# A change to a kernel

A Trainium2 kernel in raw Bass. Each change is traced through the code before it is run; then its result is given, and at the end why.

## The inputs

The reference program's inputs, by name, type and shape:

~~~text
L0_attn_hidden_states: float32 [1, 2048, 512]
L0_attn_w_in: float32 [1284, 512]
L0_attn_conv_w: float32 [768, 4]
L0_attn_conv_b: float32 [768]
L0_attn_A_log: float32 [4]
L0_attn_D: float32 [4]
L0_attn_dt_bias: float32 [4]
L0_attn_w_out: float32 [512, 512]
L0_attn_ln1_w: float32 [512]
L0_attn_ln2_w: float32 [512]
L0_attn_gate_w: float32 [1792, 512]
L0_attn_up_w: float32 [1792, 512]
L0_attn_down_w: float32 [512, 1792]
L0_ffn_qweight: int32 [512, 512]
L0_ffn_scales: float32 [512, 8]
L0_ffn_zeros: float32 [512, 8]
L0_ffn_lora_A: float32 [16, 512]
L0_ffn_lora_B: float32 [512, 16]
L0_ffn_bias: float32 [512]
~~~

## The kernel

This version passes the check below. Parts that the changes do not touch are left out, as marked.

~~~python
from contextlib import ExitStack
import concourse.bass as bass
from concourse import mybir
ALU = mybir.AluOpType
ACT = mybir.ActivationFunctionType
F32 = mybir.dt.float32
F16 = mybir.dt.float16
BF16 = mybir.dt.bfloat16
I32 = mybir.dt.int32
AX_X = mybir.AxisListType.X
P = 128
EPS = 1e-5
ACT_SCALE = 2.0 ** 10
# ... lines 14 to 20 left out
class Index:
    def __init__(self, value, least):
        self.value, self.least = value, least
    def __mul__(self, k):
        return Index(self.value * k, self.least * k)
    def __add__(self, k):
        return Index(self.value + k, self.least + k)
def at(i):
    return i.value if isinstance(i, Index) else i
def after(eng, event, count):
    sem, start = event if isinstance(event, tuple) else (event, 0)
    if isinstance(count, Index):
        assert count.least + start > 0, (sem, count.least)
        eng.wait_ge(sem, count.value + start)
    elif count > 0:
        eng.wait_ge(sem, count + start)
def build(nc, x_in, w_in_t, conv_w, conv_b, a_log, d_skip, dt_bias, w_out_t, ln1_w, ln2_w,
          gate_t, up_t, down_t, q_t, scales_t, zeros_t, lora_a, lora_b_t, bias, out):
    T, DM = x_in.shape
    KB = DM // P
    NPROJ = w_in_t.shape[1]
    H = a_log.shape[1]
# ... lines 43 to 45 left out
    NTAP = conv_w.shape[1]
# ... lines 47 to 49 left out
    ST = 512
    NS = T // ST
    CH = ST // P
    NCH = T // P
    PAIR = 2 * P
# ... lines 55 to 58 left out
    with ctx:
        def sb(name, shape, dt=F32):
            return ctx.enter_context(nc.sbuf_tensor(name, shape, dt))
        def sem(name):
            return ctx.enter_context(nc.semaphore(name))
        w_ffn = [sb(f"w_ffn{p}", [P, KB, DM], F16) for p in range(2)]
        w_in = [sb(f"w_in{p}", [P, KB, NPROJ], F16) for p in range(2)]
        w_out = sb("w_out", [P, H, DM])
# ... lines 67 to 73 stand in the diff
        szs = stage[:, CB * ST:(CB + ZB) * ST].rearrange("p (h t) -> p h t", h=ZB)
        mA = [stage[:, 1024 * p:1024 * (p + 1)].bitcast(F16).rearrange("p (i t) -> p i t", i=NS) for p in range(2)]
        mB = [stage[:, 2048 + 512 * p:2560 + 512 * p].bitcast(F16).rearrange("p (i t) -> p i t", i=2) for p in range(2)]
# ... lines 77 to 86 stand in the diff
        n0 = sb("n0", [P, DM])
# ... lines 88 to 93 stand in the diff
        hist = sb("hist", [P, CB, NTAP - 1])
        th = sb("th", [P, 2, ST])
        tm = sb("tm", [P, 2, 2, P])
        Ld = sb("Ld", [P, H, P])
        S = sb("S", [P, 2, H, P])
# ... lines 99 to 117 stand in the diff
        hb = sb("hb", [P, DM])
        cw = sb("cw", [P, CB, NTAP])
# ... lines 120 to 145 left out
        r0 = sb("r0", [P, 1])
# ... lines 147 to 151 left out
        rr = sb("rr", [P, 1])
        ssq = sb("ssq", [P, 1])
        r2 = sb("r2", [P, 2])
# ... lines 155 to 163 left out
        PS = ctx.enter_context(nc.psum_tensor("PS", [P, 8, 512], F32))
        B_FO, B_WO, B_TA, B_TB, B_G, B_CS, B_YT, B_SS = range(8)
        W_IN_PIECES = (slice(DI, DI + 2 * P), slice(DI + 2 * P, NPROJ), slice(0, DI))
        LORA_BANKS = ((0, 1, 3), (4, 5, 6))
        PLACE = [0, 1] + [2 + 2 * h for h in range(H)]
        PLACE_Z = [3 + 2 * h for h in range(H)]
        def bank(b):
# ... lines 171 to 182 stand in the diff
        s_o = [sem(f"s_o{k}") for k in range(2)]
        e_const = sem("e_const"); e_lora = sem("e_lora"); e_prep = sem("e_prep")
        e_max = sem("e_max"); e_all = sem("e_all"); e_scale = sem("e_scale"); e_whi = sem("e_whi"); e_wlo = sem("e_wlo")
# ... lines 186 to 202 stand in the diff
            for n in STARTED[which]:
                eng.sem_inc(E[n], FIRST)
# ... lines 205 to 208 left out
        def _(sp_):
            def load_x(c, j):
                sp_.dma_start(x_t[:, j, :], x_in[bass.ds(at(c * P), P), :]).then_inc(s_x[j], 16)
# ... lines 212 to 217 left out
            sp_.dma_start(zt[0:NG, :], zeros_t).then_inc(s_la, 16)
            sp_.dma_start(sc[0:NG, :], scales_t).then_inc(s_la, 16)
            sp_.wait_ge(e_zerop, 2)
            sp_.dma_start(la[0:RANK, :], lora_a).then_inc(s_la, 16)
            sp_.dma_start(lb[0:RANK, :], lora_b_t).then_inc(s_la, 16)
# ... lines 223 to 240 left out
            def load_pair(p):
                cols = bass.ds(at(p * PAIR), PAIR)
# ... lines 243 to 264 left out
        def _(po):
            n_self = [0]
            def chain(ins):
                n_self[0] += 1
                ins.then_inc(e_pool, 1)
                po.wait_ge(e_pool, n_self[0])
# ... lines 271 to 275 left out
            def xb(c, j):
                after(po, W["n0"], c + 1)
                po.tensor_tensor(x_t[:, j, :], x_t[:, j, :], hb[:, :], ALU.add).then_inc(E["xb"], 1)
# ... lines 279 to 285 left out
                po.tensor_scalar(rt[:, 0:1], v, rN[:, j:j + 1], rN[:, j:j + 1], ALU.mult, ALU.mult).then_inc(E["lc"], 1)
                after(po, W["lc"], base + 2)
                apart(po)
                po.tensor_scalar(rt[:, 1:2], rt[:, 0:1], EPS, None, ALU.add).then_inc(E["lc"], 1)
# ... lines 290 to 293 left out
                po.tensor_tensor(rr[:, :], rN[:, j:j + 1], rt[:, 2:3], ALU.mult).then_inc(E["rr"], 1)
            def scan_help1(c, j):
                cols = slice(j * P, (j + 1) * P)
# ... lines 297 to 301 left out
            def rms2(c, j):
                after(po, W["sq"], c + 1)
                apart(po)
                po.tensor_scalar(rt[:, 3:4], ssq[:, :], 1.0 / DM, EPS, ALU.mult, ALU.add).then_inc(E["ms"], 1)
                after(po, W["ms"], c + 1)
                rsqrt(r2[:, j % 2:j % 2 + 1], rt[:, 3:4]).then_inc(E["r2"], 1)
                after(po, W["x2"], c + 1)
                po.tensor_tensor(chunk_of(xs, c), chunk_of(xs, c), x2[:, j % 2, :], ALU.add).then_inc(E["xsd"], 1)
            def resident_max(n):
                po.wait_ge(e_max, n + 1)
                po.partition_all_reduce(mxa[:, n:n + 1], mx[:, n:n + 1], P, bass.bass_isa.ReduceOp.max).then_inc(e_all, 1)
            def pair_max(p):
                after(po, W["mxb"], p + 1)
                apart(po)
                po.partition_all_reduce(mxa3[:, :], mx3[:, :], P, bass.bass_isa.ReduceOp.max).then_inc(E["alb"], 1)
            start(po, "gpsimd")
            po.memset(la[:, :], 0.0).then_inc(e_zerop, 1)
            po.memset(lb[:, :], 0.0).then_inc(e_zerop, 1)
# ... lines 320 to 322 left out
            chain(po.affine_select(out=sel[:, :, :], in_=sel[:, :, :], compare_op=ALU.is_ge, fill=0.0,
                                   base=GROUP - 1, pattern=[[-P, KB], [-1, P]], channel_multiplier=GROUP))
            po.sem_inc(e_sel, 1)
# ... lines 326 to 331 stand in the diff
            ln0(1, 1)
            chain(po.memset(tri[:, :], 1.0))
            chain(po.affine_select(out=tri[:, :], in_=tri[:, :], compare_op=ALU.is_ge, fill=0.0,
# ... lines 335 to 387 left out
            with po.Fori(0, NCH // 2) as reg:
                for k in range(2):
# ... lines 390 to 405 stand in the diff
                ac.activation(h2n[:, :], x2[:, j % 2, :], ACT.Copy, scale=r2[:, j % 2:j % 2 + 1]).then_inc(E["h2n"], 1)
            def square(c, j):
                after(ac, W["x2"], c + 1)
                ac.activation(junk[:, :], x2[:, j % 2, :], ACT.Square, accum_out=ssq[:, :]).then_inc(E["sq"], 1)
            def scan1(c, j):
# ... lines 411 to 413 left out
                ac.activation(tm[:, s, :, :], PS[:, B_TB, 0:2 * P].rearrange("p (a t) -> p a t", a=2), ACT.Copy).then_inc(E["bxc"], 1)
                after(ac, W["msk"], c + 1)
                ac.activation(dec[:, :], dec[:, :], ACT.Exp).then_inc(E["dcx"], 1)
                for h in range(H):
                    last = ac.activation(Ld[:, h, :], Ld[:, h, :], ACT.Exp, bias=ncs[:, j * H + h:j * H + h + 1])
                last.then_inc(E["lex"], 1)
# ... lines 420 to 424 left out
            def scan2(c, j):
                s = j % 2
                after(ac, W["wv"], c + 1)
                for h in range(H):
                    last = ac.activation(xds[:, s, h, :], tm[:, s, 0, :], ACT.Copy, scale=wv[:, s, h:h + 1])
                last.then_inc(E["xd"], 1)
            def hi_gu(x):
                for g in range(2):
                    last = ac.activation(w_gu[0][:, g, :, x * P:(x + 1) * P], raw_gu[:, g, :, x * P:(x + 1) * P], ACT.Copy, scale=sw3[:, g:g + 1])
# ... lines 434 to 438 left out
            def conv(i, b):
# ... lines 440 to 445 left out
                last = ac.activation(xbc[:, b, :], bank(B_G + PLACE[b] % 2), ACT.Identity, scale=cw[:, b, NTAP - 1:NTAP], bias=cb[:, b:b + 1])
                last.then_inc(E["cva"], 1)
                after(ac, W["cva"], i * CB + (b + 1))
                ac.activation(hist[:, b, :], pre[:, w, ST:], ACT.Copy).then_inc(E["hst"], 1)
# ... lines 450 to 453 left out
            def tanh_z(i, h):
                after(ac, W["slz"], i * ZB + h)
                after(ac, W["pi"], i * (CB + ZB) + (PLACE_Z[h] + 1))
                ac.activation(th[:, 1, :], bank(B_CS), ACT.Tanh, scale=d_ih[:, :]).then_inc(E["tnz"], 1)
            def win(i, scan):
# ... lines 459 to 468 stand in the diff
                    tanh_z(i, h)
                    tanh(i, 2 + h)
# ... lines 471 to 473 left out
            def w_in_hi(piece):
                for k in range(KB):
                    last = ac.activation(w_in[0][:, k, piece], raw_in[:, k, piece], ACT.Copy, scale=lsw[:, k:k + 1])
                last.then_inc(e_whi, 1)
            def body(i, nxt):
                if nxt:
# ... lines 480 to 502 stand in the diff
                if nxt:
                    win(i + 1, True)
                    begin_scan(n)
# ... lines 506 to 511 stand in the diff
                scan2(n, 0)
# ... lines 513 to 532 stand in the diff
            with ac.Fori(0, NS - 1) as reg:
                body(Index(reg, 0), True)
            body(NS - 1, False)
            def cut_b(p):
# ... lines 537 to 539 left out
                ac.activation(w_dn[0], raw_d[:, :, :], ACT.Copy, scale=sw3[:, 2:3]).then_inc(E["whb"], 1)
            def step(p, k):
# ... lines 542 to 544 left out
                ac.activation(gt[:, k % 2, :], bank(2 * (k % 2)), ACT.Tanh, scale=dgh[:, :]).then_inc(E["tnb"], 1)
                after(ac, W["pr"], s + 1)
                if k >= NS:
# ... lines 548 to 550 left out
                    dst = mB[0][:, i % 2, :]
                else:
                    dst = mA[0][:, k, :]
                ac.activation(dst, gp[:, k % 2, :], ACT.Copy).then_inc(E["hib"], 1)
# ... lines 555 to 562 left out
            with ac.Fori(1, NP - 1) as reg:
# ... lines 564 to 577 stand in the diff
            def chain(ins):
                n_self[0] += 1
                ins.then_inc(e_dve, 1)
                ve.wait_ge(e_dve, n_self[0])
# ... lines 582 to 586 left out
            ve.memset(zt[:, :], 0.0).then_inc(e_zero, 1)
            ve.memset(sc[:, :], 0.0).then_inc(e_zero, 1)
# ... lines 589 to 601 left out
            def prep0(c, j):
                after(ve, s_x[j], (c * 1 + (CH - j)) * (16 // CH))
# ... lines 604 to 610 stand in the diff
                ve.wait_ge(s_q[k], 16)
                ve.wait_ge(e_lora, k + 1)
                chain(ve.tensor_tensor(wf[:, k, :], q_raw[:, k, :], bank(z), ALU.subtract))
                chain(ve.tensor_tensor(wf[:, k, :], wf[:, k, :], bank(s_), ALU.mult))
                ve.scalar_tensor_tensor(wf[:, k, :], bank(l), LORA_SCALE, wf[:, k, :], ALU.mult, ALU.add).then_inc(e_wf, 1)
                ve.wait_ge(e_wf, k + 1)
# ... lines 617 to 623 stand in the diff
                chain(ve.tensor_scalar(d_f[:, :], pw[:, 0:1], 0.5 * 2.0 ** -W_TOP / ACT_SCALE, None, ALU.mult))
            def ffn_lo():
                for k in range(KB):
                    ve.wait_ge(e_whi, k + 1)
                    ve.scalar_tensor_tensor(w_ffn[1][:, k, :], wf[:, k, :], sw[:, 0:1], w_ffn[0][:, k, :],
                                            ALU.mult, ALU.subtract).then_inc(e_wlo, 1)
# ... lines 630 to 646 left out
            def w_in_lo(n):
                ve.wait_ge(e_whi, KB + n + 1)
                piece = W_IN_PIECES[n]
                for k in range(KB):
# ... lines 651 to 668 stand in the diff
                link(ve.scalar_tensor_tensor(chunk_of(xs, c), bank(b), d_f[:, :], x_t[:, j, :], ALU.mult, ALU.add),
                     E["x1"], c + 1)
# ... lines 671 to 677 stand in the diff
                after(ve, W["Sm"], c)
# ... lines 679 to 684 left out
            def scan1(c, j):
# ... lines 686 to 689 left out
                for h in range(H):
                    last = ve.scalar_tensor_tensor(S[:, s, h, :], heads(B_G)[:, h, :], dt[:, j * H + h:j * H + h + 1], Ld[:, h, :],
                                                   ALU.mult, ALU.mult)
                last.then_inc(E["Sm"], 1)
            def gated(c, j):
                cols = slice(j * P, (j + 1) * P)
                after(ve, W["yt"], c + 1)
                ve.scalar_tensor_tensor(szs[:, :, cols], heads(B_YT), d_ih[:, :], szs[:, :, cols], ALU.mult, ALU.mult).then_inc(E["y"], 1)
            def advance(c, j):
# ... lines 699 to 701 left out
                for h in range(H):
                    last = ve.scalar_tensor_tensor(state[:, h, :], state[:, h, :], g_last[:, s, h:h + 1], heads(B_SS)[:, h, :],
                                                   ALU.mult, ALU.add)
                last.then_inc(E["stt"], 1)
            def renorm(c, j):
                after(ve, W["x2"], c)
                ve.tensor_scalar(n1[:, :], chunk_of(xs, c), muC[:, j:j + 1], rC[:, j:j + 1], ALU.subtract, ALU.mult).then_inc(E["n1"], 1)
# ... lines 709 to 712 left out
                ve.tensor_tensor(x2[:, j % 2, :], n1[:, :], bank(B_WO), ALU.add).then_inc(E["x2"], 1)
            def taps(i, b):
# ... lines 715 to 717 left out
                for k in range(NTAP - 1):
                    ins = ve.scalar_tensor_tensor(xbc[:, b, :], pre[:, w, k:k + ST], cw[:, b, k:k + 1], xbc[:, b, :],
# ... lines 720 to 762 left out
            def softplus(i):
# ... lines 764 to 768 left out
                v, m, u, s1, s2, q = (sp[:, k, :] for k in range(6))
# ... lines 770 to 808 left out
                link(ve.tensor_copy(rC[:, :], rN[:, :]), E["mrc"], i + 1)
# ... lines 810 to 813 left out
            def body(i, nxt):
# ... lines 815 to 817 left out
                for j in range(CH):
                    c = i * CH + j
                    if j == 0:
# ... lines 821 to 865 stand in the diff
                    if not nxt and j == 2:
# ... lines 867 to 872 left out
                else:
                    lo2(c)
            prep0(0, 0)
# ... lines 876 to 912 stand in the diff
            win(0, False)
# ... lines 914 to 922 left out
            def step(p, k):
# ... lines 924 to 927 left out
                ve.scalar_tensor_tensor(gp[:, w, :], gt[:, w, :], GATED_SCALE, bank(2 * w + 1), ALU.mult, ALU.mult).then_inc(E["pr"], 1)
                after(ve, W["hib"], s + 1)
                hi, lo_ = (mB[0][:, k % 2, :], mB[1][:, k % 2, :]) if k >= NS else (mA[0][:, k, :], mA[1][:, k, :])
                ve.tensor_tensor(lo_, gp[:, w, :], hi, ALU.subtract).then_inc(E["lob"], 1)
            def down(p, i):
                for t in range(CH):
                    after(ve, W["d"], p * (NS * CH) + (i * CH + t + 1))
                    c = i * CH + t
                    ve.scalar_tensor_tensor(xs[:, c, :], bank(4 + t), d_d[:, :], xs[:, c, :], ALU.mult, ALU.add).then_inc(E["dev"], 1)
            def pair(p, nxt):
                descale(p)
                for k in range(2 * NS):
# ... lines 940 to 950 left out
                    if nxt and k == 2 * NS - 2:
# ... lines 952 to 957 stand in the diff
                stats(chunk_of(xs, c), mvN[:, k, :], st6[:, k, :], E["c_st"], c * 2, E["c_ve"])
            def c_norm(c, k):
                after(ve, W["c_r"], c + 1)
                after(ve, W["c_t"], c + -1)
# ... lines 962 to 968 stand in the diff
                after(ve, s_o[k], (c + (2 - k)) * 8)
                ve.scalar_tensor_tensor(o_t[k], bank(2 + k), d_f[:, :], chunk_of(xs, c), ALU.mult, ALU.add).then_inc(E["c_o"], 1)
# ... lines 971 to 976 left out
                c_stats(2, 0)
# ... lines 978 to 987 stand in the diff
            pair(0, True)
            with ve.Fori(1, NP - 1) as reg:
# ... lines 990 to 996 left out
            for c in range(NCH - 3, NCH + 1):
                c_step(c, c % 2, left=NCH - c)
# ... lines 999 to 1007 stand in the diff
                for n, (k, a, b) in enumerate(todo):
                    ins = pe.matmul(out_, lhs(a, b, k), rhs(a, b, k), start=first and n == 0, stop=last and n == len(todo) - 1)
                return ins
            def ffn_parts(k):
# ... lines 1012 to 1014 left out
                pe.matmul(bank(z), sel[:, k, :], zt[:, :], start=True, stop=True)
# ... lines 1016 to 1045 stand in the diff
                    elif q == 1:
                        after(pe, W["gl"], i * CH)
# ... lines 1048 to 1052 left out
                        after(pe, W["slz"], i * ZB + (q // 2 - 1))
                    else:
# ... lines 1055 to 1067 stand in the diff
                after(pe, W["y"], i * CH)
                pe.matmul(PS[:, B_YT, 0:NT], tri[:, :], dA[:, :], start=True, stop=True).then_inc(E["csm"], 1)
            def s1(c, i, j):
                cols = slice(j * P, (j + 1) * P)
                if j == 0:
# ... lines 1073 to 1081 stand in the diff
                if j == 0:
                    after(pe, W["slz"], (i + 1) * ZB)
                else:
                    after(pe, W["gl"], c)
                for h in range(H):
                    n = j * H + h
                    last = pe.matmul(heads(B_CS)[:, h, :], dA[:, n:n + 1].broadcast_to([P, P]), tri[:, :], start=True, stop=True)
                last.then_inc(E["cs"], 1)
            def s1_bc(c, i, j):
                cols = slice(j * P, (j + 1) * P)
                if j == 0:
                    after(pe, W["sl"], (i + 1) * CB)
                else:
                    after(pe, W["Sm"], c)
                pe.matmul(heads(B_G), xbc[:, 1, cols], xbc[:, 2:CB, cols], start=True, stop=True).then_inc(E["g"], 1)
            def s2_diag(c, j):
                s = j % 2
                cols = slice(j * P, (j + 1) * P)
                after(pe, W["Sd"], c + 1)
                after(pe, W["bxc"], c + 1)
                after(pe, W["y"], c)
                pe.matmul(heads(B_YT), tm[:, s, 0, :], S[:, s, :, :], start=True, stop=False)
            def s2_state(c, j):
                s = j % 2
                cols = slice(j * P, (j + 1) * P)
                after(pe, W["cp"], c + 1)
                after(pe, W["stt"], c)
                for h in range(H):
                    last = pe.matmul(heads(B_YT)[:, h, :], state[:, h, :], xbc[:, 2 + h, cols], start=False, stop=h == H - 1)
                last.then_inc(E["yt"], 1)
                after(pe, W["xd"], c + 1)
                pe.matmul(heads(B_SS), tm[:, s, 1, :], xds[:, s, :, :], start=True, stop=True).then_inc(E["ss"], 1)
            def w(c, j, with_t1):
                after(pe, W["y"], c + 1)
                after(pe, W["x2"], c)
                for h in range(H):
                    if with_t1 and h == H // 2:
                        t1(c + CH, j)
                    last = pe.matmul(bank(B_WO), szs[:, h, j * P:(j + 1) * P], w_out[:, h, :], start=h == 0, stop=h == H - 1)
                last.then_inc(E["wo"], 1)
            def body(i, nxt):
                if nxt:
# ... lines 1124 to 1154 stand in the diff
                    s1_bc(n, i + 1, 0)
            def keep_warm():
                for _ in range(N_WARM):
                    pe.matmul(bank(B_SS), junk[:, 0:P], junk[:, :], start=True, stop=True)
# ... lines 1159 to 1179 stand in the diff
            pe.wait_ge(e_sel, 1)
            ffn_parts(0)
# ... lines 1182 to 1208 left out
            def gate_up(p, k):
# ... lines 1210 to 1216 left out
                for g in range(2):
                    last = product(bank(2 * (k % 2) + g), lambda a, b, kb: w_gu[b][:, g, kb, x * P:(x + 1) * P],
                                   lambda a, b, kb: h2T[a][:, kb, i * ST:(i + 1) * ST], KB)
                last.then_inc(E["gu"], 1)
            def down(p, i):
# ... lines 1222 to 1224 left out
                for t in range(CH):
                    n = p * (NS * CH) + (i * CH + t)
                    after(pe, W["dev"], n + -(CH - 1))
                    cols = slice(t * P, (t + 1) * P)
                    product(bank(4 + t), lambda a, b, kb: (mA[a][:, i, cols] if kb == 0 else mB[a][:, i % 2, cols]),
                            lambda a, b, kb: w_dn[b][:, kb, :], 2).then_inc(E["d"], 1)
            def pair(p, first=False, last=False):
# ... lines 1232 to 1238 stand in the diff
                    gate_up(p, k)
                if last:
                    after(pe, W["pr"], NP * 2 * NS - 1)
                    c_t(0, 0)
                    c_t(1, 1)
# ... lines 1244 to 1256 stand in the diff
            with pe.Fori(1, NP - 1) as reg:
                pair(Index(reg, 1))
# ... lines 1259 to 1308 left out
~~~

## The check

Each version is built for the chip and then run in the instruction-level simulator with its race detector on. The run must end, and the outputs must be finite and agree with the reference within bounds. A version can fail by a data race, a semaphore race, a deadlock, NaN or inf, wrong values, a read of memory that it has not written, or a refusal by the build. The simulator fills memory that was never written with NaN and refuses most reads of bytes that still belong to an earlier tile.

## Change 1, to the kernel above

~~~diff
--- before.py
+++ after.py
@@ -67,7 +67,8 @@
         raw_gu = sb("raw_gu", [P, 2, KB, PAIR])
         raw_d = sb("raw_d", [P, 2, DM])
         xs = sb("xs", [P, NCH, DM])
-        h2T = [sb(f"h2T{p}", [P, KB, T], F16) for p in range(2)]
+        h2 = sb("h2", [P, 2, KB, T], F16)
+        h2T = [h2[:, p, :, :] for p in range(2)]
         stage = sb("stage", [P, KB * NPROJ])
         raw_in = stage[:, :].rearrange("p (k n) -> p k n", k=KB)
         xbc = stage[:, 0:CB * ST].rearrange("p (b t) -> p b t", b=CB)
@@ -77,10 +78,9 @@
         gt = stage[:, 3072:4096].rearrange("p (i t) -> p i t", i=2)
         gp = stage[:, 4096:5120].rearrange("p (i t) -> p i t", i=2)
         half = sb("half", [P, 2 * (2 * KB * P + KB * ST)], F16)
-        nT = [[half[:, (2 * s + p) * KB * P:(2 * s + p + 1) * KB * P].rearrange("p (k t) -> p k t", k=KB)
-               for p in range(2)] for s in range(2)]
-        hT = [half[:, 4 * KB * P + p * KB * ST:4 * KB * P + (p + 1) * KB * ST].rearrange("p (k t) -> p k t", k=KB)
-              for p in range(2)]
+        nT = [half[:, 2 * s * KB * P:2 * (s + 1) * KB * P].rearrange("p (a k t) -> p a k t", a=2, k=KB)
+              for s in range(2)]
+        hT = half[:, 4 * KB * P:4 * KB * P + 2 * KB * ST].rearrange("p (a k t) -> p a k t", a=2, k=KB)
         w_gu = [half[:, 2048 * p:2048 * (p + 1)].rearrange("p (g k n) -> p g k n", g=2, k=KB) for p in range(2)]
         w_dn = [half[:, 4096 + 1024 * p:5120 + 1024 * p].rearrange("p (b n) -> p b n", b=2) for p in range(2)]
         x_t = sb("x_t", [P, CH, DM])
@@ -88,6 +88,7 @@
         hn = sb("hn", [P, DM])
         h2n = sb("h2n", [P, DM])
         n1 = sb("n1", [P, DM])
+        n0_p, hn_p, h2n_p = (sb(name, [P, 2, DM], F16) for name in ("n0_p", "hn_p", "h2n_p"))
         x2 = sb("x2", [P, 2, DM])
         junk = sb("junk", [P, DM], BF16)
         pre = sb("pre", [P, 2, ST + NTAP - 1])
@@ -99,19 +100,18 @@
         ecs = sb("ecs", [P, H, P])
         xds = sb("xds", [P, 2, H, P])
         state = sb("state", [P, H, P])
-        q_raw = h2T[0][:, :, :].rearrange("p k t -> p (k t)").bitcast(I32)[:, 0:KB * DM].rearrange("p (k n) -> p k n", k=KB)
-        wf = h2T[1][:, :, :].rearrange("p k t -> p (k t)").bitcast(F32)[:, KB * DM:2 * KB * DM].rearrange("p (k n) -> p k n", k=KB)
+        early = h2[:, :, :, :].rearrange("p a k t -> p (a k t)")
+        q_raw = early.bitcast(I32)[:, 0:KB * DM].rearrange("p (k n) -> p k n", k=KB)
+        wf = early.bitcast(F32)[:, KB * DM:2 * KB * DM].rearrange("p (k n) -> p k n", k=KB)
         NG = zeros_t.shape[0]
-        zt = sb("zt", [P, DM])
-        sc = sb("sc", [P, DM])
-        sel = sb("sel", [P, KB, P])
-        la = sb("la", [P, DM])
-        lb = sb("lb", [P, DM])
-        cT = [[x_t[:, s, p * 256:(p + 1) * 256].bitcast(F16).rearrange("p (k t) -> p k t", k=KB)
-               for p in range(2)] for s in range(2)]
+        zt, sc, la, lb = (early.bitcast(F32)[:, (2 * KB + n) * DM:(2 * KB + n + 1) * DM] for n in range(4))
+        sel = early.bitcast(F32)[:, (2 * KB + 4) * DM:(2 * KB + 4) * DM + KB * P].rearrange("p (k r) -> p k r", k=KB)
+        cT = [x_t[:, s, :].bitcast(F16).rearrange("p (a k t) -> p a k t", a=2, k=KB) for s in range(2)]
         o_t = [x_t[:, 2 + s, :] for s in range(2)]
         c_n = [n0, hn]
+        c_np = [n0_p, hn_p]
         ident = sb("ident", [P, P])
+        ident16 = sb("ident16", [P, P], F16)
         tri = sb("tri", [P, P])
         mask = sb("mask", [P, P])
         d_diag = sb("d_diag", [P, H, P])
@@ -171,12 +171,12 @@
             return PS[:, b, :]
         def heads(b):
             return PS[:, b, :].rearrange("p (h q) -> p h q", h=H)
-        def blocks(b):
-            return PS[:, b, :].rearrange("p (k t) -> p k t", k=KB)
+        def parts(b):
+            return PS[:, b, :].bitcast(F16).rearrange("p (a k t) -> p a k t", a=2, k=KB)
         def chunk_of(t, c):
             return t[:, bass.ds(at(c), 1), :].rearrange("p o n -> p (o n)")
         def tokens_of(t, c):
-            return t[:, :, bass.ds(at(c * P), P)]
+            return t[:, :, :, bass.ds(at(c * P), P)]
         s_x = [sem(f"s_x{j}") for j in range(CH)]
         s_q = [sem(f"s_q{k}") for k in range(KB)]; s_la = sem("s_la"); s_small = sem("s_small")
         s_win = [sem(f"s_win{k}") for k in range(KB)]; s_wout = sem("s_wout"); s_raw = sem("s_raw")
@@ -186,17 +186,17 @@
         e_id = sem("e_id"); e_zero = sem("e_zero"); e_zerop = sem("e_zerop")
         e_aexp = sem("e_aexp"); e_sel = sem("e_sel"); e_wf = sem("e_wf"); e_dve = sem("e_dve"); e_pool = sem("e_pool")
         spare = {n: sem("e_spare_" + n) for n in ("vector", "gpsimd")}
-        names = ("st0 ve0 r0 n0 xb t0 hi0 lo0 f x1 st1 ve1 lc rr hn t1 hi1 lo1 mrc "
+        names = ("st0 ve0 r0 n0 xb hi0 lo0 t0 tc0 f x1 st1 ve1 lc rr hn hi1 lo1 t1 tc1 mrc "
                  "pi cva hst tapx tap tnh sl tnz slz dtm spx dtp spu dta csm ncs "
                  "bx bxc cs msk lex dcx wv ecs gl g Sm Sd cp xd yt y ss stt "
-                 "n1 wo x2 sq ms r2 h2n t2 hi2 lo2 xsd").split()
+                 "n1 wo x2 sq ms r2 h2n hi2 lo2 t2 tc2 xsd").split()
         E = {n: sem("e_" + n) for n in names}
         for n in "gu tnb vb pr hib lob d dev wa wb whb fdx mxb alb scx scb dsx dsc".split():
             E[n] = sem("b_" + n)
-        for n in "ve r n t hi lo f xb o st".split():
+        for n in "ve r n hi lo t tc f xb o st".split():
             E["c_" + n] = sem("c_" + n)
         FIRST = 2
-        STARTED = {"vector": "x2 y stt lo2 Sm c_o".split(), "gpsimd": ["xsd"], "scalar": [],
+        STARTED = {"vector": "x2 y stt Sm c_o".split(), "gpsimd": ["xsd"], "scalar": ["tc2"],
                    "tensor": "yt ss t2".split()}
         W = {n: (s, FIRST if any(n in of for of in STARTED.values()) else 0) for n, s in E.items()}
         def start(eng, which):
@@ -326,6 +326,7 @@
             chain(po.memset(ident[:, :], 0.0))
             chain(po.affine_select(out=ident[:, :], in_=ident[:, :], compare_op=ALU.not_equal, fill=1.0,
                                    base=0, pattern=[[-1, P]], channel_multiplier=1))
+            chain(po.tensor_copy(ident16[:, :], ident[:, :]))
             chain(po.memset(mhalf[:, :], -0.5))
             po.sem_inc(e_id, 1)
             ln0(0, 0)
@@ -390,16 +391,29 @@
                     c_norm(Index(reg, 0) * 2 + k, k)
         @block.scalar
         def _(ac):
+            start(ac, "scalar")
             def hi0(c, j):
+                after(ac, W["n0"], c + 1)
+                after(ac, W["t0"], c)
+                ac.activation(n0_p[:, 0, :], n0[:, :], ACT.Copy, scale=ACT_SCALE).then_inc(E["hi0"], 1)
+            def tc0(c, j):
                 after(ac, W["t0"], c + 1)
                 after(ac, W["f"], c + -1)
-                ac.activation(nT[j % 2][0], blocks(B_TA), ACT.Copy, scale=ACT_SCALE).then_inc(E["hi0"], 1)
-            def hi1(c, j, b=B_TA):
+                ac.activation(nT[j % 2], parts(B_TA), ACT.Copy).then_inc(E["tc0"], 1)
+            def hi1(c, j):
+                after(ac, W["hn"], c + 1)
+                after(ac, W["t1"], c)
+                ac.activation(hn_p[:, 0, :], hn[:, :], ACT.Copy, scale=ACT_SCALE).then_inc(E["hi1"], 1)
+            def tc1(c, j, b=B_TA):
                 after(ac, W["t1"], c + 1)
-                ac.activation(hT[0][:, :, j * P:(j + 1) * P], blocks(b), ACT.Copy, scale=ACT_SCALE).then_inc(E["hi1"], 1)
+                ac.activation(hT[:, :, :, j * P:(j + 1) * P], parts(b), ACT.Copy).then_inc(E["tc1"], 1)
             def hi2(c):
+                after(ac, W["h2n"], c + 1)
+                after(ac, W["t2"], c)
+                ac.activation(h2n_p[:, 0, :], h2n[:, :], ACT.Copy, scale=ACT_SCALE).then_inc(E["hi2"], 1)
+            def tc2(c):
                 after(ac, W["t2"], c + 1)
-                ac.activation(tokens_of(h2T[0], c), blocks(B_TB), ACT.Copy, scale=ACT_SCALE).then_inc(E["hi2"], 1)
+                ac.activation(tokens_of(h2, c), parts(B_TB), ACT.Copy).then_inc(E["tc2"], 1)
             def norm2(c, j):
                 after(ac, W["r2"], c + 1)
                 after(ac, W["t2"], c)
@@ -459,10 +473,11 @@
                 conv(i, 0)
                 if scan:
                     norm2(i * CH + -1, CH - 1)
+                    hi2(i * CH + -1)
                 conv(i, 1)
                 tanh(i, 0)
                 if scan:
-                    hi2(i * CH + -1)
+                    tc2(i * CH + -1)
                 tanh(i, 1)
                 for h in range(H):
                     conv(i, 2 + h)
@@ -480,23 +495,35 @@
                     n = (i + 1) * CH
                 for j in range(CH):
                     c = i * CH + j
-                    if nxt and j:
-                        hi1(n + (j - 1), j - 1)
+                    if nxt and j == 0:
+                        hi0(n, 0)
+                    if nxt and j == 1:
+                        hi1(n, 0)
+                    if nxt and 0 < j < CH - 1:
+                        hi0(n + (j + 1), j + 1)
                     if j:
                         norm2(c + -1, j - 1)
+                    if nxt and j == 1:
+                        tc1(n, 0)
                     if j < CH - 1:
                         scan1(c + 1, j + 1)
-                    if nxt and j == 0:
-                        hi0(n, 0)
+                    if j:
+                        hi2(c + -1)
                     if j < CH - 1:
                         scan_exp(c + 1, j + 1)
                         scan2(c + 1, j + 1)
-                    if nxt and j < CH - 1:
-                        hi0(n + (j + 1), j + 1)
+                    if nxt and j == 0:
+                        tc0(n, 0)
+                        hi0(n + 1, 1)
+                        tc0(n + 1, 1)
+                    if nxt and 0 < j < CH - 1:
+                        tc0(n + (j + 1), j + 1)
+                    if nxt and j:
+                        hi1(n + j, j)
                     if j:
-                        hi2(c + -1)
-                    if nxt and j == CH - 1:
-                        hi1(n + j, j)
+                        tc2(c + -1)
+                    if nxt and j:
+                        tc1(n + j, j)
                     square(c, j)
                     if not nxt and j == 2:
                         cut_a(0)
@@ -506,6 +533,7 @@
                 else:
                     norm2(c, CH - 1)
                     hi2(c)
+                    tc2(c)
             def begin_scan(n):
                 scan1(n, 0)
                 scan_exp(n, 0)
@@ -513,20 +541,28 @@
             hi0(0, 0)
             ac.wait_ge(s_small, 16 * 8)
             ac.activation(a_neg[:, :], al[:, :], ACT.Exp).then_inc(e_aexp, 1)
+            tc0(0, 0)
             hi0(1, 1)
+            tc0(1, 1)
             ac.wait_ge(e_scale, 1)
             for k in range(KB):
                 ac.activation(w_ffn[0][:, k, :], wf[:, k, :], ACT.Copy, scale=sw[:, 0:1]).then_inc(e_whi, 1)
             hi0(2, 2)
-            hi1(0, 0, B_TB)
+            tc0(2, 2)
             hi0(3, 3)
-            hi1(1, 1, B_TB)
+            hi1(0, 0)
+            tc0(3, 3)
+            tc1(0, 0, B_TB)
+            hi1(1, 1)
+            tc1(1, 1, B_TB)
             ac.wait_ge(e_scale, 2)
             w_in_hi(W_IN_PIECES[0])
-            hi1(2, 2, B_TB)
+            hi1(2, 2)
+            tc1(2, 2, B_TB)
             w_in_hi(W_IN_PIECES[1])
+            hi1(3, 3)
+            tc1(3, 3, B_TB)
             w_in_hi(W_IN_PIECES[2])
-            hi1(3, 3, B_TB)
             ac.wait_ge(e_wlo, KB + len(W_IN_PIECES))
             win(0, False)
             begin_scan(0)
@@ -564,14 +600,21 @@
                 pair(Index(reg, 1), True)
             pair(NP - 1, False)
             def c_hi(c, k):
+                after(ac, W["c_n"], c + 1)
+                after(ac, W["c_t"], c + -1)
+                ac.activation(c_np[k][:, 0, :], c_n[k][:, :], ACT.Copy, scale=ACT_SCALE).then_inc(E["c_hi"], 1)
+            def c_tc(c, k):
                 after(ac, W["c_t"], c + 1)
                 after(ac, W["c_f"], c + -1)
-                ac.activation(cT[k][0], blocks(k), ACT.Copy, scale=ACT_SCALE).then_inc(E["c_hi"], 1)
+                ac.activation(cT[k], parts(k), ACT.Copy).then_inc(E["c_tc"], 1)
             c_hi(0, 0)
             c_hi(1, 1)
+            c_tc(0, 0)
+            c_tc(1, 1)
             with ac.Fori(1, NCH // 2) as reg:
                 for k in range(2):
                     c_hi(Index(reg, 1) * 2 + k, k)
+                    c_tc(Index(reg, 1) * 2 + k, k)
         @block.vector
         def _(ve):
             n_self = [0]
@@ -604,7 +647,7 @@
                 stats(x_t[:, j, :], mv0[:, :], st6[:, 0, :], E["st0"], c * 2, E["ve0"])
             def norm0(c, j):
                 after(ve, W["r0"], c + 1)
-                after(ve, W["t0"], c)
+                after(ve, W["lo0"], c)
                 ve.tensor_scalar(n0[:, :], x_t[:, j, :], mv0[:, 0:1], r0[:, :], ALU.subtract, ALU.mult).then_inc(E["n0"], 1)
             def ffn_weight(k):
                 z, s_, l = LORA_BANKS[k % 2]
@@ -617,7 +660,7 @@
                 chain(ve.tensor_reduce(mxf[:, k:k + 1], wf[:, k, :], AX_X, ALU.max, apply_absolute_value=True))
             def ffn_scale():
                 ve.tensor_reduce(mx[:, 0:1], mxf[:, :], AX_X, ALU.max).then_inc(e_max, 1)
-                lo0(1, 1)
+                norm0(2, 2)
                 ve.wait_ge(e_all, 1)
                 power_of_two(pw[:, 0:1], sw[:, 0:1], mxa[:, 0:1], chain)
                 ve.sem_inc(e_scale, 1)
@@ -651,18 +694,17 @@
                     last = ve.scalar_tensor_tensor(w_in[1][:, k, piece], raw_in[:, k, piece], lsw[:, k:k + 1], w_in[0][:, k, piece],
                                                    ALU.mult, ALU.subtract)
                 last.then_inc(e_wlo, 1)
-            def lo(dst, src_bank, hi):
-                return ve.scalar_tensor_tensor(dst, blocks(src_bank), ACT_SCALE, hi, ALU.mult, ALU.subtract)
+            def lo(pair_, src):
+                return ve.scalar_tensor_tensor(pair_[:, 1, :], src[:, :], ACT_SCALE, pair_[:, 0, :], ALU.mult, ALU.subtract)
             def lo0(c, j):
                 after(ve, W["hi0"], c + 1)
-                lo(nT[j % 2][1], B_TA, nT[j % 2][0]).then_inc(E["lo0"], 1)
-            def lo1(c, j, b=B_TA):
+                lo(n0_p, n0).then_inc(E["lo0"], 1)
+            def lo1(c, j):
                 after(ve, W["hi1"], c + 1)
-                cols = slice(j * P, (j + 1) * P)
-                lo(hT[1][:, :, cols], b, hT[0][:, :, cols]).then_inc(E["lo1"], 1)
+                lo(hn_p, hn).then_inc(E["lo1"], 1)
             def lo2(c):
                 after(ve, W["hi2"], c + 1)
-                lo(tokens_of(h2T[1], c), B_TB, tokens_of(h2T[0], c)).then_inc(E["lo2"], 1)
+                lo(h2n_p, h2n).then_inc(E["lo2"], 1)
             def x1_stats(c, j, b=B_FO):
                 after(ve, W["f"], c + 1)
                 after(ve, W["xb"], c + 1)
@@ -671,7 +713,7 @@
                 stats(chunk_of(xs, c), mvN[:, j, :], st6[:, 1, :], E["st1"], c * 2, E["ve1"])
             def norm1(c, j):
                 after(ve, W["rr"], c + 1)
-                after(ve, W["t1"], c)
+                after(ve, W["lo1"], c)
                 ve.tensor_scalar(hn[:, :], chunk_of(xs, c), mvN[:, j, 0:1], rr[:, :], ALU.subtract, ALU.mult).then_inc(E["hn"], 1)
             def masked(c, j):
                 after(ve, W["cs"], c + 1)
@@ -821,45 +863,47 @@
                         masked(c + 1, 1)
                         if nxt:
                             norm0(n, 0)
-                            prep0(n + 1, 1)
                         weights(c + 1, 1)
                         if nxt:
                             lo0(n, 0)
+                            prep0(n + 1, 1)
+                        gated(c, 0)
+                        if nxt:
                             norm0(n + 1, 1)
-                        gated(c, 0)
                         advance(c, 0)
                         scan1(c + 1, 1)
                         if nxt:
+                            lo0(n + 1, 1)
                             prep0(n + 2, 2)
                         renorm(c, 0)
                         if nxt:
                             x1_stats(n, 0)
-                            lo0(n + 1, 1)
+                            norm0(n + 2, 2)
                     else:
+                        if nxt and j == 1:
+                            norm1(n, 0)
+                            lo1(n, 0)
+                        renorm(c, j)
+                        if nxt and j < CH - 1:
+                            lo0(n + (j + 1), j + 1)
+                        if nxt and j < CH - 2:
+                            prep0(n + (j + 2), j + 2)
                         if nxt:
-                            if j < CH - 1:
-                                norm0(n + (j + 1), j + 1)
-                            lo1(n + (j - 1), j - 1)
-                        renorm(c, j)
-                        if nxt:
-                            if j < CH - 2:
-                                prep0(n + (j + 2), j + 2)
                             x1_stats(n + j, j)
+                        if nxt and j < CH - 2:
+                            norm0(n + (j + 2), j + 2)
                         if j < CH - 1:
                             masked(c + 1, j + 1)
                             weights(c + 1, j + 1)
                         gated(c, j)
+                        if nxt:
+                            norm1(n + j, j)
                         advance(c, j)
+                        if nxt:
+                            lo1(n + j, j)
                         if j < CH - 1:
                             scan1(c + 1, j + 1)
-                        if nxt and j < CH - 1:
-                            lo0(n + (j + 1), j + 1)
-                    if nxt:
-                        norm1(n + j, j)
-                    if j:
                         lo2(c + -1)
-                    if nxt and j == CH - 1:
-                        lo1(n + j, j)
                     residual2(c, j)
                     if not nxt and j == 1:
                         fold(0)
@@ -876,37 +920,37 @@
             norm0(0, 0)
             prep0(1, 1)
             ffn_weight(0)
+            lo0(0, 0)
             ffn_weight(1)
             norm0(1, 1)
-            lo0(0, 0)
             prep0(2, 2)
             ffn_weight(2)
+            lo0(1, 1)
             ffn_weight(3)
             ffn_scale()
-            norm0(2, 2)
             ffn_lo()
             prep0(3, 3)
             w_in_max(0)
+            lo0(2, 2)
             x1_stats(0, 0, B_FO)
-            lo0(2, 2)
             norm0(3, 3)
             norm1(0, 0)
             w_in_max(1)
+            lo0(3, 3)
             x1_stats(1, 1, B_WO)
-            lo1(0, 0, B_TB)
-            lo0(3, 3)
+            lo1(0, 0)
             norm1(1, 1)
             w_in_max(2)
             x1_stats(2, 2, B_FO)
+            lo1(1, 1)
             w_in_max(3)
             w_in_scale()
-            lo1(1, 1, B_TB)
             norm1(2, 2)
             x1_stats(3, 3, B_WO)
             w_in_lo(0)
-            lo1(2, 2, B_TB)
+            lo1(2, 2)
             norm1(3, 3)
-            lo1(3, 3, B_TB)
+            lo1(3, 3)
             w_in_lo(1)
             w_in_lo(2)
             keep_stats(0)
@@ -952,6 +996,7 @@
                         cut_a(p + 1)
                 if not nxt:
                     c_lo(0, 0)
+                    c_lo(1, 1)
                 down(p, NS - 2)
                 down(p, NS - 1)
             def c_stats(c, k):
@@ -962,7 +1007,7 @@
                 ve.tensor_scalar(c_n[k][:, :], chunk_of(xs, c), mvN[:, k, 0:1], rN[:, k:k + 1], ALU.subtract, ALU.mult).then_inc(E["c_n"], 1)
             def c_lo(c, k):
                 after(ve, W["c_hi"], c + 1)
-                lo(cT[k][1], k, cT[k][0]).then_inc(E["c_lo"], 1)
+                lo(c_np[k], c_n[k]).then_inc(E["c_lo"], 1)
             def c_out(c, k):
                 after(ve, W["c_f"], c + 1)
                 after(ve, W["c_xb"], c + 1)
@@ -978,10 +1023,10 @@
             def c_step(c, k, first=False, left=NCH):
                 if left > 2:
                     c_norm(c + 2, k)
-                if left > 1:
-                    c_lo(c + 1, 1 - k)
                 if not first:
                     c_out(c + -1, 1 - k)
+                if left > 2:
+                    c_lo(c + 2, k)
                 if left > 3:
                     c_stats(c + 3, 1 - k)
             after(ve, W["xsd"], NCH)
@@ -999,9 +1044,10 @@
         @block.tensor
         def _(pe):
             start(pe, "tensor")
-            def transpose4(b, src):
-                for k in range(KB):
-                    last = pe.transpose(blocks(b)[:, k, :], src[:, k * P:(k + 1) * P], ident[:, :])
+            def transposes(b, src):
+                for a in range(2):
+                    for k in range(KB):
+                        last = pe.transpose(parts(b)[:, a, k, :], src[:, a, k * P:(k + 1) * P], ident16[:, :])
                 return last
             def product(out_, lhs, rhs, n_k, first=True, last=True):
                 todo = [(k, a, b) for k in range(n_k) for a, b in PARTS]
@@ -1016,30 +1062,31 @@
                 pe.matmul(bank(s_), sel[:, k, :], sc[:, :], start=True, stop=True)
                 pe.matmul(bank(l), la[:, k * P:(k + 1) * P], lb[:, :], start=True, stop=True).then_inc(e_lora, 1)
             def t0(c, j):
-                after(pe, W["n0"], c + 1)
+                after(pe, W["lo0"], c + 1)
                 if j == 1:
-                    after(pe, W["lo0"], c)
+                    after(pe, W["tc0"], c)
                 if j >= 2:
-                    after(pe, W["lo1"], c + -1)
-                transpose4(B_TA, n0).then_inc(E["t0"], 1)
+                    after(pe, W["tc1"], c + -1)
+                transposes(B_TA, n0_p).then_inc(E["t0"], 1)
             def f(c, j):
-                after(pe, W["lo0"], c + 1)
+                after(pe, W["tc0"], c + 1)
                 after(pe, W["x1"], c)
-                product(bank(B_FO), lambda a, b, k: nT[j % 2][a][:, k, :], lambda a, b, k: w_ffn[b][:, k, :], KB).then_inc(E["f"], 1)
+                product(bank(B_FO), lambda a, b, k: nT[j % 2][:, a, k, :], lambda a, b, k: w_ffn[b][:, k, :], KB).then_inc(E["f"], 1)
             def t1(c, j):
-                after(pe, W["hn"], c + 1)
-                after(pe, W["lo0"], (c + 2) if j < CH - 1 else (c + 1))
-                after(pe, W["lo1"], c)
-                transpose4(B_TA, hn).then_inc(E["t1"], 1)
+                after(pe, W["lo1"], c + 1)
+                if j < CH - 1:
+                    after(pe, W["tc0"], c + 2)
+                else:
+                    after(pe, W["tc1"], c)
+                transposes(B_TA, hn_p).then_inc(E["t1"], 1)
             def t2(c, scans_copied):
-                after(pe, W["h2n"], c + 1)
+                after(pe, W["lo2"], c + 1)
                 after(pe, W["bxc"], scans_copied)
-                after(pe, W["lo2"], c)
-                transpose4(B_TB, h2n).then_inc(E["t2"], 1)
+                transposes(B_TB, h2n_p).then_inc(E["t2"], 1)
             at_place = {PLACE[b]: DI + b * P for b in range(CB)} | {PLACE_Z[h]: h * P for h in range(ZB)}
             def win(i, scan):
                 NB = CB + ZB
-                after(pe, W["lo1"], i * CH + CH)
+                after(pe, W["tc1"], i * CH + CH)
                 for q in range(NB):
                     if q == 0:
                         after(pe, W["Sm"], i * CH)
@@ -1055,13 +1102,13 @@
                         after(pe, W["cva"], i * CB + (q // 2 + 1))
                     if not scan and q in (2, 3):
                         pe.wait_ge(e_wlo, KB + q)
-                    product(bank(B_G + q % 2), lambda a, b, k: w_in[b][:, k, at_place[q]:at_place[q] + P], lambda a, b, k: hT[a][:, k, :], KB).then_inc(E["pi"], 1)
+                    product(bank(B_G + q % 2), lambda a, b, k: w_in[b][:, k, at_place[q]:at_place[q] + P], lambda a, b, k: hT[:, a, k, :], KB).then_inc(E["pi"], 1)
                     if scan and q == 1:
                         t2(i * CH + -1, i * CH)
                     if q == 5:
                         after(pe, W["stt"], i * CH)
                         for j in range(CH):
-                            last = product(PS[:, B_SS, j * H:(j + 1) * H], lambda a, b, k: hT[a][:, k, j * P:(j + 1) * P],
+                            last = product(PS[:, B_SS, j * H:(j + 1) * H], lambda a, b, k: hT[:, a, k, j * P:(j + 1) * P],
                                            lambda a, b, k: w_in[b][:, k, NPROJ - H:NPROJ], KB)
                         last.then_inc(E["dtm"], 1)
                 after(pe, W["dta"], i + 1)
@@ -1073,9 +1120,9 @@
                     after(pe, W["sl"], i * CB + 2)
                 after(pe, W["bxc"], c)
                 if j == 0:
-                    after(pe, W["lo2"], c)
-                if j == CH - 1:
-                    after(pe, W["lo2"], c + -2)
+                    after(pe, W["tc2"], c)
+                if j >= 2:
+                    after(pe, W["tc2"], c + -2)
                 for n in range(2):
                     last = pe.transpose(PS[:, B_TB, n * P:(n + 1) * P], xbc[:, n, cols], ident[:, :])
                 last.then_inc(E["bx"], 1)
@@ -1124,31 +1171,25 @@
                     n = (i + 1) * CH
                 for j in range(CH):
                     c = i * CH + j
-                    if j == 0:
-                        s1(c + 1, i, 1)
-                        if nxt:
-                            t0(n, 0)
-                        s2_diag(c, 0)
-                        s2_state(c, 0)
-                        s1_bc(c + 1, i, 1)
-                        if nxt:
-                            f(n, 0)
-                            t0(n + 1, 1)
-                    else:
-                        if nxt:
-                            t1(n + (j - 1), j - 1)
-                            f(n + j, j)
-                        if j < CH - 1:
-                            s1(c + 1, i, j + 1)
-                        s2_diag(c, j)
-                        s2_state(c, j)
-                        if j < CH - 1:
-                            s1_bc(c + 1, i, j + 1)
-                        if nxt and j < CH - 1:
-                            t0(n + (j + 1), j + 1)
+                    if nxt and j:
+                        f(n + j, j)
+                    if nxt and j == 1:
+                        t1(n, 0)
+                    if j < CH - 1:
+                        s1(c + 1, i, j + 1)
+                    s2_diag(c, j)
+                    s2_state(c, j)
+                    if nxt and j == 0:
+                        t0(n, 0)
+                    if j < CH - 1:
+                        s1_bc(c + 1, i, j + 1)
+                    if nxt and j == 0:
+                        f(n, 0)
+                    if nxt and j < CH - 1:
+                        t0(n + (j + 1), j + 1)
                     if j:
                         t2(c + -1, i * CH + (min(j + 1, CH - 1) + 1))
-                    w(c, j, nxt and j == CH - 1)
+                    w(c, j, nxt and j > 0)
                 if nxt:
                     win(i + 1, True)
                     s1(n, i + 1, 0)
@@ -1159,21 +1200,21 @@
             pe.wait_ge(e_zero, 1)
             keep_warm()
             def first_t0(c):
-                after(pe, W["n0"], c + 1)
-                after(pe, W["lo0"], c)
-                transpose4(B_TA, n0).then_inc(E["t0"], 1)
+                after(pe, W["lo0"], c + 1)
+                after(pe, W["tc0"], c)
+                transposes(B_TA, n0_p).then_inc(E["t0"], 1)
             def first_t1(c):
-                after(pe, W["hn"], c + 1)
-                after(pe, W["lo1"], c)
-                transpose4(B_TB, hn).then_inc(E["t1"], 1)
+                after(pe, W["lo1"], c + 1)
+                after(pe, W["tc1"], c)
+                transposes(B_TB, hn_p).then_inc(E["t1"], 1)
             def first_f(c):
-                after(pe, W["lo0"], c + 1)
+                after(pe, W["tc0"], c + 1)
                 after(pe, W["x1"], c - 1)
                 for k in range(KB):
                     if c == 0:
                         pe.wait_ge(e_wlo, k + 1)
                     for a, b in PARTS:
-                        last = pe.matmul(bank((B_FO, B_WO)[c % 2]), nT[c % 2][a][:, k, :], w_ffn[b][:, k, :],
+                        last = pe.matmul(bank((B_FO, B_WO)[c % 2]), nT[c % 2][:, a, k, :], w_ffn[b][:, k, :],
                                          start=(k, a, b) == (0, *PARTS[0]), stop=(k, a, b) == (KB - 1, *PARTS[-1]))
                 last.then_inc(E["f"], 1)
             pe.wait_ge(s_la, 64)
@@ -1232,7 +1273,7 @@
                 for k in range(NS + 2):
                     if first and k == 1:
                         t2(NCH - 1, NCH)
-                        after(pe, W["lo2"], NCH)
+                        after(pe, W["tc2"], NCH)
                     gate_up(p, k)
                 for k in range(NS + 2, 2 * NS):
                     down(p, k - NS - 2)
@@ -1244,13 +1285,13 @@
                 down(p, NS - 2)
                 down(p, NS - 1)
             def c_t(c, k):
-                after(pe, W["c_n"], c + 1)
-                after(pe, W["c_lo"], c + -1)
-                transpose4(k, c_n[k]).then_inc(E["c_t"], 1)
+                after(pe, W["c_lo"], c + 1)
+                after(pe, W["c_tc"], c + -1)
+                transposes(k, c_np[k]).then_inc(E["c_t"], 1)
             def c_f(c, k):
-                after(pe, W["c_lo"], c + 1)
+                after(pe, W["c_tc"], c + 1)
                 after(pe, W["c_o"], c + -1)
-                product(bank(2 + k), lambda a, b, kb: cT[k][a][:, kb, :], lambda a, b, kb: w_ffn[b][:, kb, :], KB).then_inc(E["c_f"], 1)
+                product(bank(2 + k), lambda a, b, kb: cT[k][:, a, kb, :], lambda a, b, kb: w_ffn[b][:, kb, :], KB).then_inc(E["c_f"], 1)
             after(pe, W["x2"], NCH)
             after(pe, W["stt"], NCH)
             pair(0, first=True)
~~~

### Trace

1. The diff in order.
- `h2` replaces two `h2T` tensors. `nT`, `hT`, `cT` become pair views [P, 2, KB, t]. `n0_p`, `hn_p`, `h2n_p` and `ident16` are new.
- `q_raw`, `wf`, `zt`, `sc`, `la`, `lb`, `sel` become slices of `early`.
- `blocks` becomes `parts`, an F16 view of one bank. Semaphores `tc0 tc1 tc2 c_tc` are added. `STARTED` loses `lo2` and gains `tc2` on scalar.
- Pool copies `ident16`. ACT splits hi and tc. DVE `lo` now reads SBUF.
- PE transposes 8 fp16 blocks, and t0, t1, t2, f, s1, c_t, c_f wait differently. The prologue and final phase are reordered on ACT and DVE, and `body` on ACT, DVE and PE.

2. Layout. KB = 4, P = 128 and DM = 512 (the bank tiles force this). The old `wf` slice in `h2T[1]` needed KB*T/2 >= 2*KB*DM, so T >= 2048. `early` then holds at least 8192 fp32. The slices end at (8+4)*512 + 512 = 6656 and are disjoint. `nT` uses half[0:2048] and `hT` half[2048:6144], which is exactly `half`. `cT[s]` is 512 fp32 = 1024 fp16. Space shrinks: 10 KiB is freed against 6.25 KiB added.

3. Does anything overwrite `early` while it is needed? The first other writer is `tc2`, after `t2` of chunk 0. PE has by then executed every `ffn_parts`, and ACT waited `e_wlo >= KB + len(W_IN_PIECES)`, behind DVE's reads of `wf`. Closed.

4. Operand legality. `parts(b)` is 2*4*128 fp16 = 2048 bytes, one bank. Input, identity and output of the transpose are all F16. The Trainium skill's PSUM page says transposes write the input dtype and pair 2-byte elements into aligned words; runs of 128 at even starts fit that. ACT reads fp16 PSUM, which the page allows, and no ACT or DVE instruction writes narrow data to PSUM. `ident16` is copied through `chain` before `po.sem_inc(e_id, 1)`.

5. Numbers. `hi` = fp16(1024*n), `lo` = fp16(1024*n - hi), as before but made before the transpose. Moving fp16 values is exact, and the tc copies carry no second scale.

6. Index asserts. With i = 0, `hi2(c + -1)` at j=1 waits t2 with least 0 plus FIRST 2, fine. `s1` at j=2 waits `tc2` with `c + -2`, least 0 plus 2, fine because `start(ac, "scalar")` adds 2. `lo2` waits now occur with count c+1 only, so start 0 suffices. Increments of `tc2` all come from ACT.

7. Single buffers. `norm0(c)` waits lo0 >= c, so `hi0(c-1)` and `lo0(c-1)` have read `n0`. `hi0(c)` waits t0 >= c before overwriting `n0_p`; `lo0` follows it. `hn` is alike. `norm2(c)` waits t2 >= c, which implies `lo2(c-1)` finished with `h2n`.

8. Bank B_TA in a steady body. PE order is t0(n), t0(n+1), t1(n), t0(n+2), t1(n+1), t0(n+3), t1(n+2), t1(n+3). Waits: t0(n+1) tc0 >= n+1; t1(n) tc0 >= n+2; t0(n+2) tc1 >= n+1; t1(n+1) tc0 >= n+3; t0(n+3) tc1 >= n+2; t1(n+2) tc0 >= n+4; t1(n+3) tc1 >= n+3. Each names the previous user's copy. t0(n) is covered by `win`'s tc1 wait. `tc0` waits f >= c-1, protecting `nT`.

9. Bank B_TB: `t2` lost its wait on the previous copy. At j=1 and 2 an `s1` lies between; s1 at j=2 and 3 waits tc2 >= c-2 and t2 waits `bxc`. At j=3 there is no s1: may t2(c2) hit tc2(c1)? It waits lo2(c2), which waits hi2(c2), issued on ACT after tc2(c1). The skill's TensorE page gives ACT a strict FIFO, so tc2(c1) is done. In `win`, t2(c3) has the same chain through hi2(c3).

10. Cycle test, j=0. PE s1(c1) enables DVE `masked`, norm0(n), then ACT hi0(n), DVE lo0(n), PE t0(n), s1_bc. ACT scan1 and scan2 need msk and wv, both already issued; tc0(n) and hi0(n+1) follow. DVE gated, advance and scan1 need yt, ss and g, all reachable. lo0(n+1) needs hi0(n+1); then t0(n+1), w(c0).

11. j=1. norm1(n), hi1(n), lo1(n), t1(n), tc1(n), s1(c2), masked(c2), scan1. hi0(n+2) uses norm0(n+2), issued before. gated(c1) needs yt from s2_state(c1), norm1(n+1) feeds hi1(n+1), then lo1(n+1), DVE scan1(c2), lo2(c0), t2(c0), tc2(c0), and t1(n+1) inside w(c1). No cycle is printed. j=2 repeats this one chunk on, without norm1(n), hi1(n), lo1(n), t1(n) and tc1(n), and j=3 drops the scan calls.

12. Statistics: prep0(n+3) now follows norm0(n+2), so `mv0` is consumed first; norm0(n+3) follows prep0(n+3). x1_stats and norm1 alternate per chunk, so `rr` is read before the next statistics are signalled.

13. Does the Pool order fit the earlier norm0 calls? norm0(n+2) now precedes residual2(c0), and norm0(n+3) precedes masked(c2). Pool's loop is left out, so this stays open; nothing printed shows a conflict. DVE `win`, where `lo2` must precede anything needing PE's third product, is also left out.

14. Prologue. PE waits `e_sel` and runs `ffn_parts(0)`, so ffn_weight(0) then lo0(0) can run. lo0(1) now follows ffn_weight(2), which needs ffn_parts(2); its place against `first_t0(1)` is left out. Later: lo0(2), f(0), x1(0), norm0(3), norm1(0), lo0(3), x1(1), lo1(0), t1(0), tc1(0), hi1(1) has no printed loop; w_in_lo(0) waits only for w_in_hi(0), reachable after tc1(1).

15. Hand-over. gate_up(0, 0) reads tokens of chunks 0 to 3, covered by s1's tc2 wait; k=1 waits tc2 >= NCH. c_lo(0) and c_lo(1) precede DVE `down`, and c_t(0), c_t(1) precede PE `down`. c_norm(c+2) waits c_t >= c+1; c_lo runs for 2..NCH-1 through left > 2. c_t waits c_tc >= c-1 for its bank, and c_tc waits c_f >= c-1 for `cT`. Ordered.

16. Weighing. The riskiest new access is t2 at j=3 overwriting B_TB; `after(pe, W["lo2"], c + 1)` through ACT's in-order `hi2` closes it. Remaining risk is a deadlock in the unprinted Pool, `win` or prologue order. The printed lines point to a pass.

Verdict before the run: it passes the check (chance of passing: 77 in 100).

### Result

The version passed the check.

## Why change 1 passed

A near version deadlocked:

~~~text
DeadlockException: Deadlock detected!
simulate(): machine quiescent with 8 timeline(s) still parked — deadlock:
  Core 0: PE waits for DVE, DVE waits for ACT, ACT waits for PE.
  The program has branches, so an instruction said to be still to come may never run.
  Core 0: PE is stuck at I-3454 (EventSemaphore, just before kernel.py:1049): e_lo1 (Sem153) is 4 and must be >= 5. DVE I-1914 (TensorScalarPtr, kernel.py:697) would add 1, but DVE is stuck at it; 3 more instructions would add to it.
[cut]
~~~

From that version to this one:

~~~diff
--- before.py
+++ after.py
@@ -498,8 +498,12 @@
                     if nxt and j == 0:
                         hi0(n, 0)
+                    if nxt and j == 1:
+                        hi1(n, 0)
                     if nxt and 0 < j < CH - 1:
                         hi0(n + (j + 1), j + 1)
                     if j:
                         norm2(c + -1, j - 1)
+                    if nxt and j == 1:
+                        tc1(n, 0)
                     if j < CH - 1:
                         scan1(c + 1, j + 1)
@@ -513,7 +517,4 @@
                         hi0(n + 1, 1)
                         tc0(n + 1, 1)
-                    if nxt and j == 1:
-                        hi1(n, 0)
-                        tc1(n, 0)
                     if nxt and 0 < j < CH - 1:
                         tc0(n + (j + 1), j + 1)
~~~

The place most easily broken is the start of trip j=1. PE issues `t1(n, 0)` ahead of `s1(c + 1, i, j + 1)`, and `t1` begins with `after(pe, W["lo1"], c + 1)`. DVE's `lo1(n, 0)` waits for `hi1(n, 0)`. ACT must therefore issue `hi1(n, 0)` before anything that needs the later `s1`. In the passing version it does: `hi1(n, 0)` stands ahead of `scan1(c + 1, j + 1)`, whose copy out of `B_TB` takes what that `s1` writes.

The near version issued `hi1(n, 0)` and `tc1(n, 0)` only after `scan1`, `scan_exp` and `scan2`. ACT's scan then waited for PE's `s1`, PE waited at `t1` for `lo1`, and DVE's `lo1` waited for ACT's `hi1`. The message gives this ring: PE for DVE, DVE for ACT, ACT for PE. Its count fits the first trip, where n = CH = 4: `e_lo1` is 4 and must be at least 5. The ACT instruction is not named in the printed part, so `scan1` is likely its place.

The deciding rule comes from the code: each engine meets its waits in issue order, so an `after` holds back everything behind it. On overwrites, `t2` is ordered behind the earlier `tc2` through `lo2` and ACT's in-order `hi2`.

On a chip. No chip run of this version is shown, and a pass in the simulator leaves that open.

The trace in hindsight. The forecast was right. Step 11 decided the place that mattered: it walks norm1(n), hi1(n), lo1(n), t1(n), tc1(n), s1(c2) and finds no cycle. It does not say that this depends on ACT issuing `hi1(n, 0)` before `scan1`, which is the order the near version broke. Steps 8 and 9 close the `B_TA` and `B_TB` overwrites from printed waits. Steps 13 and 14 left the Pool loop, DVE `win` and the place of `first_t0(1)` open, as their lines are left out; the pass settles those doubts for the simulated run.

To carry over. When a split or reordering makes one engine wait early for a value produced through two others, check that each producer is issued ahead of any wait that needs the first engine's later instructions, trip by trip.
